# A change to a kernel

A Trainium2 kernel in Tile for eight cores. Each change is traced through the code before it is run; then its result is given, and at the end why.

## The inputs

From the reference program:

~~~python
kernel_name = 'mk_hybrid_d1_jaxref_r4_208a9e'
~~~

The reference program's inputs, by name, type and shape, before any split over the cores:

~~~text
L0_attn_a_x: bfloat16 [4, 2048, 256]
L0_attn_a_w_qkv: bfloat16 [256, 768]
L0_attn_a_w_proj: bfloat16 [256, 256]
L0_attn_a_b_proj: bfloat16 [256]
L0_attn_b_Wq: bfloat16 [256, 256]
L0_attn_b_Wk: bfloat16 [256, 256]
L0_attn_b_Wv: bfloat16 [256, 256]
L0_attn_b_Wo: bfloat16 [256, 256]
L0_ffn_CB: bfloat16 [256, 256]
L0_ffn_SCB: bfloat16 [256]
L0_ffn_bias: bfloat16 [256]
~~~

## The kernel

This version passes the check below. Parts that the changes do not touch are left out, as marked.

~~~python
import numpy as np
import ml_dtypes
import concourse.bass as bass
import concourse.tile as tile
from concourse import mybir
BF = mybir.dt.bfloat16
F32 = mybir.dt.float32
HF = mybir.dt.float16
AF = mybir.ActivationFunctionType
ALU = mybir.AluOpType
AX = mybir.AxisListType
EPS = 1e-5
ALPHA = 16 * 0.0175
BETA = 16 * 36.75
GROUPS = [list(range(8))]
L_MIN, L_MAX = 1e-30, 1e34
RERUN_ABOVE = 0
def input_shard_spec():
    return {}
def _consts():
    eps = float(np.finfo(np.float32).eps)
    idx = np.arange(2048, dtype=np.float32)
# ... lines 23 to 33 left out
    cm = np.zeros((128, 4, 128), np.float32)
# ... lines 35 to 49 left out
def _exact_consts():
    q, j = np.arange(128)[:, None], np.arange(192)[None, :]
    am = np.zeros((16, 128, 192), np.float32)
    for n in range(16):
        t = n * 128 - 32 + j
        am[n] = np.where((j - q >= 0) & (j - q <= 64) & (t >= 0) & (t < 2048), 0.0, -1e30)
    cmk = np.where(np.arange(3968)[None, :] <= np.arange(128)[:, None] + 1920, 0.0, -1e30).astype(np.float32)
    hm = (np.arange(128)[:, None] // 16 == np.arange(8)[None, :]).astype(np.float32)
    b = ml_dtypes.bfloat16
    return am.astype(b), cmk.astype(b), hm, np.eye(128).astype(np.float16)
def _exact_path(tc, ins, out, pos_tok):
# ... lines 61 to 68 left out
    PADDED = 2112
    qa_d = nc.dram_tensor("x_qa", [8192, 256], HF)
    ka_d = nc.dram_tensor("x_ka", [4 * PADDED, 256], HF)
    va_d = nc.dram_tensor("x_va", [4 * PADDED, 256], HF)
    x2_d = nc.dram_tensor("x_x2", [8192, 256], F32)
    qb_d = nc.dram_tensor("x_qb", [8192, 256], HF)
    kb_d = nc.dram_tensor("x_kb", [8192, 256], HF)
    vb_d = nc.dram_tensor("x_vb", [8192, 256], HF)
    from contextlib import ExitStack
    with ExitStack() as ctx:
        ep = lambda **k: ctx.enter_context(tc.tile_pool(**k))
        cst = ep(name="xcst", bufs=1)
        wk = ep(name="xwk", bufs=1)
        pb = ep(name="xpb", bufs=1, space=bass.MemoryType.PSUM)
        pt = ep(name="xpt", bufs=2, space=bass.MemoryType.PSUM)
        idh_t = cst.tile([128, 128], HF, name="x_idh")
        nc.sync.dma_start(out=idh_t[:], in_=id_d[:, :])
        idh = idh_t[:]
        hm = cst.tile([128, 8], F32, name="x_hmt")
        nc.sync.dma_start(out=hm[:], in_=hm_d[:, :])
        cmk = cst.tile([128, 3968], BF, name="x_cmkt")
        nc.sync.dma_start(out=cmk[:], in_=cmk_d[:, :])
        wqkv = cst.tile([128, 2, 768], BF, name="x_wqkv")
        nc.sync.dma_start(out=wqkv[:], in_=ins["L0_attn_a_w_qkv"].rearrange("(t p) n -> p t n", p=128))
        wb = cst.tile([128, 2, 768], BF, name="x_wb")
        for i, nm in enumerate(["L0_attn_b_Wq", "L0_attn_b_Wk", "L0_attn_b_Wv"]):
            nc.sync.dma_start(out=wb[:, :, 256 * i:256 * i + 256], in_=ins[nm].rearrange("(t p) n -> p t n", p=128))
        wp = cst.tile([128, 2, 256], BF, name="x_wp")
        nc.sync.dma_start(out=wp[:], in_=ins["L0_attn_a_w_proj"].rearrange("(t p) n -> p t n", p=128))
        wo = cst.tile([128, 2, 256], BF, name="x_wo")
        nc.sync.dma_start(out=wo[:], in_=ins["L0_attn_b_Wo"].rearrange("(t p) n -> p t n", p=128))
        brow = cst.tile([128, 2, 256], BF, name="x_brow")
        nc.sync.dma_start(out=brow[:, 0, :], in_=ins["L0_attn_a_b_proj"].rearrange("(o n) -> o n", o=1).to_broadcast([128, 256]))
        nc.sync.dma_start(out=brow[:, 1, :], in_=ins["L0_ffn_bias"].rearrange("(o n) -> o n", o=1).to_broadcast([128, 256]))
        cb = cst.tile([128, 2, 256], BF, name="x_cb")
        nc.sync.dma_start(out=cb[:], in_=ins["L0_ffn_CB"].rearrange("(t p) n -> p t n", p=128))
        scb = cst.tile([128, 2], BF, name="x_scb")
        nc.sync.dma_start(out=scb[:], in_=ins["L0_ffn_SCB"].rearrange("(t p) -> p t", p=128))
        scbf = cst.tile([128, 2], F32, name="x_scbf")
        nc.vector.tensor_scalar_mul(scbf[:], scb[:], 1.0 / 127.0)
        cbs = cst.tile([128, 2, 256], HF, name="x_cbs")
        for t in range(2):
            nc.vector.tensor_scalar_mul(cbs[:, t, :], cb[:, t, :], scbf[:, t:t + 1])
        eps_t = cst.tile([128, 1], F32, name="x_eps")
        nc.vector.memset(eps_t[:], EPS)
        zero = cst.tile([32, 256], HF, name="x_zero")
# ... lines 115 to 119 left out
        def transposed(src, name, rows=(128,)):
            n = sum(rows)
            dst = wk.tile([128, 2, n], HF, name=name)
            ps = pt.tile([128, 2, 512], HF, name="x_pt")
            o = 0
            for s, r in zip(src, rows):
                for kt in range(2):
                    nc.tensor.transpose(ps[:, kt, o:o + r], s[:, kt * 128:(kt + 1) * 128], idh[0:r, 0:r])
                o += r
            nc.vector.tensor_copy(out=dst[:], in_=ps[:, :, 0:n])
            return dst
        cbt = cst.tile([128, 2, 256], HF, name="x_cbt")
        ps = pt.tile([128, 2, 2, 128], HF, name="x_pt")
# ... lines 133 to 136 left out
        def layernorm(src, name):
            st = wk.tile([128, 6], F32, name="x_st")
            mv = wk.tile([128, 2], F32, name="x_mv")
            rs = wk.tile([128, 1], F32, name="x_rs")
            yn = wk.tile([128, 256], HF, name=name)
            nc.vector.bn_stats(out=st[:], in_=src)
            nc.vector.bn_aggr(out=mv[:], in_=st[:])
            nc.scalar.activation(rs[:], mv[:, 1:2], AF.Ln, bias=eps_t[:])
            nc.scalar.activation(rs[:], rs[:], AF.Exp, scale=-0.5)
            nc.vector.tensor_scalar(yn[:], src, mv[:, 0:1], rs[:], op0=ALU.subtract, op1=ALU.mult)
            return yn
        def project(yT, w, n, c0=0):
            ps = pt.tile([128, n], F32, name="x_pt")
            for t in range(2):
                nc.tensor.matmul(ps[:], yT[:, t, 0:128], w[:, t, c0:c0 + n], start=t == 0, stop=t == 1)
            return ps
        def ffn(dst, src):
            yn = layernorm(src, "x_ynf")
            yT = transposed([yn[:]], "x_yTf")
            ps = project(yT, cbt, 256)
            tmp = wk.tile([128, 256], F32, name="x_ff")
            nc.vector.tensor_add(tmp[:], src, brow[:, 1, :])
            nc.vector.tensor_add(dst, tmp[:], ps[:])
        def softmax_pv(S, mask, K, scale, v_of, on, head):
            sm = wk.tile([128, K], F32, name="x_sm")
            nc.vector.tensor_add(sm[:], S, mask)
            m = wk.tile([128, 1], F32, name="x_m")
            nc.vector.tensor_reduce(m[:], sm[:], axis=AX.X, op=ALU.max)
            nm = wk.tile([128, 1], F32, name="x_nm")
            nc.vector.tensor_scalar_mul(nm[:], m[:], -scale)
            P = wk.tile([128, K], HF, name="x_P")
            l = wk.tile([128, 1], F32, name="x_l")
            nc.scalar.activation(P[:], sm[:], AF.Exp, bias=nm[:], scale=scale)
            nc.vector.tensor_reduce(l[:], P[:], axis=AX.X, op=ALU.add)
            r = wk.tile([128, 1], F32, name="x_r")
            nc.vector.reciprocal(r[:], l[:])
            nb = (K + 127) // 128
            PT = wk.tile([128, nb, 128], HF, name="x_PT")
            for b0 in range(0, nb, 4):
                ps = pt.tile([128, 4, 128], HF, name="x_pt")
# ... lines 177 to 180 left out
            po = pt.tile([128, 16], F32, name="x_pt")
# ... lines 182 to 185 left out
        with tc.For_i(0, 4, 1) as b:
            with tc.For_i(0, 16, 1) as n:
                xt = wk.tile([128, 256], BF, name="x_xt")
                nc.sync.dma_start(out=xt[:], in_=x[bass.ds(b * 2048 + n * 128, 128), :])
                yT = transposed([layernorm(xt[:], "x_yn")[:]], "x_yT")
                qkv = wk.tile([128, 768], HF, name="x_qkv")
# ... lines 192 to 197 left out
        with tc.For_i(0, 4, 1) as b:
            with tc.For_i(0, 16, 1) as n:
                row = b * 2048 + n * 128
                prow = b * PADDED + n * 128
                q = wk.tile([128, 256], HF, name="x_q")
                k = wk.tile([128, 2, 256], HF, name="x_k")
                v = wk.tile([128, 2, 256], HF, name="x_v")
                xt = wk.tile([128, 256], BF, name="x_xt2")
                am = wk.tile([128, 192], BF, name="x_amt")
                pos = wk.tile([128, 16], BF, name="x_post")
# ... lines 208 to 216 left out
                on = wk.tile([128, 256], HF, name="x_on")
                for h in range(16):
                    qm = wk.tile([128, 128], HF, name="x_qm")
                    nc.vector.tensor_scalar_mul(qm[:], qT[:, h // 8, :], hm[:, h % 8:h % 8 + 1])
                    S = pb.tile([128, 2048], F32, name="x_S")
# ... lines 222 to 225 left out
                x1 = wk.tile([128, 256], F32, name="x_x1")
                nc.vector.tensor_add(x1[:], xt[:], brow[:, 0, :])
                nc.vector.tensor_add(x1[:], x1[:], ps[:])
                x2 = wk.tile([128, 256], F32, name="x_x2t")
# ... lines 230 to 232 left out
                for i, d in enumerate((qb_d, kb_d, vb_d)):
                    ps = project(yT, wb, 256, 256 * i)
                    o = wk.tile([128, 256], HF, name=f"x_o{i}")
# ... lines 236 to 242 left out
        with tc.For_i(0, 4, 1) as b:
            kT = cst.tile([128, 2, 2048], HF, name="x_kTb")
            v = cst.tile([128, 16, 256], HF, name="x_vb_t")
            ks = cst.tile([128, 16, 256], HF, name="x_ks")
# ... lines 247 to 251 left out
            with tc.For_i(0, 16, 1) as n:
                row = b * 2048 + n * 128
                q = wk.tile([128, 256], HF, name="x_qb2")
                x2 = wk.tile([128, 256], F32, name="x_x2b")
# ... lines 256 to 258 left out
                mask = wk.tile([128, 2048], BF, name="x_cmask")
                nc.vector.tensor_copy(out=mask[:], in_=cmk[:, bass.ds(1920 - n * 128, 2048)])
                on = wk.tile([128, 256], HF, name="x_onb")
                for h in range(16):
                    qm = wk.tile([128, 128], HF, name="x_qmb")
                    nc.vector.tensor_scalar_mul(qm[:], qT[:, h // 8, :], hm[:, h % 8:h % 8 + 1])
                    S = pb.tile([128, 2048], F32, name="x_S")
# ... lines 266 to 269 left out
                x3 = wk.tile([128, 256], F32, name="x_x3")
                nc.vector.tensor_add(x3[:], x2[:], ps[:])
                ot = wk.tile([128, 256], BF, name="x_out")
                ffn(ot[:], x3[:])
                nc.sync.dma_start(out=outf[bass.ds(row, 128), :], in_=ot[:])
def kernel(tc: tile.TileContext, ins: dict, outs: list) -> None:
# ... lines 276 to 283 left out
    pid = nc.partition_id()
# ... lines 285 to 287 left out
    with ExitStack() as ctx:
        ep = lambda **k: ctx.enter_context(tc.tile_pool(**k))
        cst = ep(name="cst", bufs=1)
        wk = ep(name="wk", bufs=2)
# ... lines 292 to 295 left out
        w1 = ep(name="w1", bufs=1)
        psS = ep(name="psS", bufs=2, space=bass.MemoryType.PSUM)
        psO = ep(name="psO", bufs=1, space=bass.MemoryType.PSUM)
        psA = ep(name="psA", bufs=1, space=bass.MemoryType.PSUM)
        psM = ep(name="psM", bufs=2, space=bass.MemoryType.PSUM)
        nc.scalar.preload_act_table_set("natural_log_exp_and_others")
        xh, xo = [], []
        def load_x(c, eng):
            h = xin.tile([128, 3, 256], BF, name="xh")
            o = xin.tile([128, 2, 256], BF, name="xo")
# ... lines 306 to 320 left out
        cm = cst.tile([128, 4, 128], BF, name="cm")
        nc.scalar.dma_start(out=cm[:], in_=cm_d[:, :, :])
        wqkv = cst.tile([128, 2, 768], BF, name="wqkv")
        nc.scalar.dma_start(out=wqkv[:], in_=ins["L0_attn_a_w_qkv"].rearrange("(t p) n -> p t n", p=128))
        load_x(0, nc.sync)
        vm = cst.tile([128, 4], F32, name="vm")
        nc.scalar.dma_start(out=vm[:], in_=vm_d[bass.ds(par, 1), :, :].rearrange("o p n -> p (o n)"))
        band = cst.tile([128, 64], BF, name="band")
        nc.sync.dma_start(out=band[:], in_=band_d[:, :])
        load_x(1, nc.sync)
        brow = cst.tile([128, 2, 256], BF, name="brow")
        nc.sync.dma_start(out=brow[:, 0, :], in_=ins["L0_attn_a_b_proj"].rearrange("(o n) -> o n", o=1).to_broadcast([128, 256]))
        nc.sync.dma_start(out=brow[:, 1, :], in_=ins["L0_ffn_bias"].rearrange("(o n) -> o n", o=1).to_broadcast([128, 256]))
        wproj = cst.tile([128, 2, 256], BF, name="wproj")
        nc.sync.dma_start(out=wproj[:], in_=ins["L0_attn_a_w_proj"].rearrange("(t p) n -> p t n", p=128))
        cb = cst.tile([128, 2, 256], BF, name="cb")
        nc.sync.dma_start(out=cb[:], in_=ins["L0_ffn_CB"].rearrange("(t p) n -> p t n", p=128))
        scb = cst.tile([128, 2], BF, name="scb")
        nc.sync.dma_start(out=scb[:], in_=ins["L0_ffn_SCB"].rearrange("(t p) -> p t", p=128))
        wqkvb = cst.tile([128, 3, 2, 128], BF, name="wqkvb")
        for i, nm in enumerate(["L0_attn_b_Wq", "L0_attn_b_Wk", "L0_attn_b_Wv"]):
            nc.sync.dma_start(out=wqkvb[:, i], in_=ins[nm][:, bass.ds(par * 128, 128)].rearrange("(t p) n -> p t n", p=128))
        load_x(2, nc.sync)
        load_x(3, nc.sync)
        wo = cst.tile([128, 4, 256], BF, name="wo")
        nc.gpsimd.memset(wo[:].rearrange("p a n -> p (a n)").bitcast(F32), 0.0)
        for g in range(4):
            nc.sync.dma_start(
                out=wo[32 * g:32 * g + 16, :, :],
                in_=ins["L0_attn_b_Wo"].rearrange("(a g d) n -> g d a n", g=4, d=16)[g],
            )
        ident = cm[:, 0, :]
        idh_t = cst.tile([128, 128], HF, name="idh")
        nc.vector.tensor_copy(out=idh_t[:], in_=ident)
        idh = idh_t[:]
        wbpad = cst.tile([128, 2, 2, 2, 4, 32], BF, name="wbpad")
        nc.gpsimd.memset(wbpad[:].rearrange("p t i u g d -> p (t i u g d)").bitcast(F32), 0.0)
        for t in range(2):
            for i in range(2):
                nc.gpsimd.tensor_copy(
                    out=wbpad[:, t, i, :, :, 0:16].rearrange("p u g d -> p (u g) d"),
                    in_=wqkvb[:, i, t, :].rearrange("p (h d) -> p h d", d=16),
                )
        eps_t = cst.tile([128, 1], F32, name="eps")
        nc.vector.memset(eps_t[:], EPS)
        x2 = cst.tile([128, 4, 2, 256], F32, name="x2")
        qz = [cst.tile([128, 4, 512], HF, name=f"qz{u}") for u in range(2)]
        for q in qz:
            nc.gpsimd.memset(q[:].rearrange("p g t -> p (g t)").bitcast(F32), 0.0)
        kT = cst.tile([128, 2, 2048], HF, name="kT")
        vB = cst.tile([128, 16, 152], HF, name="vB")
        nc.gpsimd.memset(vB[:].rearrange("p k n -> p (k n)").bitcast(F32), 0.0)
        nc.gpsimd.memset(vB[:, :, 0:136].rearrange("p k (h d) -> p k h d", d=17)[:, :, :, 16:17], 1.0)
        lst = cst.tile([128, 256], F32, name="lst")
        ysend = [cst.tile([128, 2, 256], HF, name=f"ysend{c}") for c in range(4)]
        osend = [cst.tile([128, 8, 2, 256], HF, name=f"osend{c}") for c in range(1)] * 4
        fsend = [cst.tile([128, 2, 256], BF, name=f"fsend{c}") for c in range(4)]
        yrecv = [cst.tile([128, 8, 2, 256], HF, name=f"yrecv{c}") for c in range(4)]
        orecv = [cst.tile([128, 8, 2, 256], HF, name=f"orecv{c}") for c in range(2)] + [yrecv[1], yrecv[0]]
        for o in osend[0:1]:
            nc.gpsimd.memset(o[:].rearrange("p s a f -> p (s a f)").bitcast(F32), 0.0)
        ones = cst.tile([128, 128], BF, name="ones")
        nc.vector.memset(ones[:], 1.0)
        flagrecv = cst.tile([128, 8, 8], F32, name="flagrecv")
        frecv = [nc.dram_tensor(f"frecv{c}", [128, 8, 2, 256], BF) for c in range(4)]
        def layernorm(dst, src, n, eng=None):
            T = len(src)
            st = wk3.tile([128, T, 6], F32, name="ln_st", tag="ln_st")
            mv = wk3.tile([128, T, 2], F32, name="ln_mv", tag="ln_mv")
            rs = wk3.tile([128, T], F32, name="ln_rs", tag="ln_rs")
            for i in range(T):
                r = n[i]
                nc.vector.bn_stats(out=st[0:r, i, :], in_=src[i])
            for i in range(T):
                r = n[i]
                nc.vector.bn_aggr(out=mv[0:r, i, :], in_=st[0:r, i, :])
            yield
            groups = []
            for i in range(T):
                if groups and groups[-1][2] == n[i]:
                    groups[-1][1] = i + 1
                else:
                    groups.append([i, i + 1, n[i]])
            for a, b, r in groups:
                nc.scalar.activation(rs[0:r, a:b], mv[0:r, a:b, 1], AF.Ln, bias=eps_t[0:r, :])
            for a, b, r in groups:
                nc.scalar.activation(rs[0:r, a:b], rs[0:r, a:b], AF.Exp, scale=-0.5)
            yield
            for i in range(T):
                r = n[i]
                (eng or nc.vector).tensor_scalar(dst[i], src[i], mv[0:r, i, 0:1], rs[0:r, i:i + 1], op0=ALU.subtract, op1=ALU.mult)
            yield
            if eng is not None:
                yield
        def transposed(dst, src, rows):
            ps = psM.tile([128, 2, 512], HF, name="pm")
            o = 0
            for s, r in zip(src, rows):
                for kt in range(2):
                    nc.tensor.transpose(ps[:, kt, o:o + r], s[:, kt * 128:(kt + 1) * 128], idh[0:r, 0:r])
                o += r
            nc.vector.tensor_copy(out=dst, in_=ps[:, :, 0:o])
        def ffn(dst, src, pool, tag, eng=None):
            srcb = pool.tile([128, 2, 256], F32, name="srcb" + tag)
            for i in range(2):
                nc.gpsimd.tensor_add(srcb[:, i], src[i], brow[:, 1, :])
            yn = pool.tile([128, 2, 256], HF, name="yn_f" + tag)
            yield from layernorm([yn[:, 0], yn[:, 1]], src, [128, 128], eng)
            hT = pool.tile([128, 2, 256], HF, name="hT" + tag)
            transposed(hT[:], [yn[:, 0], yn[:, 1]], [128, 128])
            yield
            for i in range(2):
                ps = psM.tile([128, 256], F32, name="pm")
                for kt in range(2):
                    nc.tensor.matmul(ps[:], hT[:, kt, 128 * i:128 * i + 128], cbt[:, kt, :], start=kt == 0, stop=kt == 1)
                nc.vector.tensor_add(dst[i], srcb[:, i], ps[:])
            yield
        cbt = cst.tile([128, 2, 256], HF, name="cbt")
        def prep_ffn():
            scbf = cst.tile([128, 2], F32, name="scbf")
            nc.vector.tensor_scalar_mul(scbf[:], scb[:], 1.0 / 127.0)
            cbs = cst.tile([128, 2, 256], HF, name="cbs")
            for t in range(2):
                nc.vector.tensor_scalar_mul(cbs[:, t, :], cb[:, t, :], scbf[:, t:t + 1])
            pt = psM.tile([128, 2, 2, 128], HF, name="pm")
            for kt in range(2):
                for nt in range(2):
                    nc.tensor.transpose(pt[:, kt, nt, :], cbs[:, nt, kt * 128:(kt + 1) * 128], idh)
            nc.vector.tensor_copy(out=cbt[:], in_=pt[:].rearrange("p a b n -> p a (b n)"))
        def stage_a(cc, c):
            ramp = c < 2
            h = xh[c]
            yn = wk.tile([128, 3, 256], HF, name="yn")
            rows = [128, 128, 64]
            xb = wk.tile([128, 2, 256], F32, name="xb")
            for i in range(2):
                nc.gpsimd.tensor_add(xb[:, i], xo[c][:, i], brow[:, 0, :])
            yield from layernorm([yn[0:r, i] for i, r in enumerate(rows)], [h[0:r, i] for i, r in enumerate(rows)], rows, None if ramp else nc.gpsimd)
            yT = wk.tile([128, 2, 320], HF, name="yT")
            transposed(yT[:], [yn[0:r, i] for i, r in enumerate(rows)], rows)
            yield
            ka = wk.tile([128, 2, 320], HF, name="ka")
            qa = wk.tile([128, 2, 4, 2, 64], HF, name="qa")
            for T in range(2):
                ps = psM.tile([128, 320], F32, name="pm")
                for t in range(2):
                    nc.tensor.matmul(ps[:], wqkv[:, t, 256 + 128 * T:384 + 128 * T], yT[:, t, :], start=t == 0, stop=t == 1)
                if ramp:
                    nc.scalar.copy(ka[:, T], ps[:])
                else:
                    nc.vector.tensor_copy(out=ka[:, T], in_=ps[:])
                if not ramp:
                    yield
                ps = psM.tile([128, 256], F32, name="pm")
                for t in range(2):
                    nc.tensor.matmul(ps[:], wqkv[:, t, 128 * T:128 * T + 128], yT[:, t, 32:288], start=t == 0, stop=t == 1)
                for e in range(2):
                    if ramp:
                        nc.scalar.mul(qa[:, T, :, e, :], ps[:].rearrange("p (s q) -> p s q", s=4), vm[:, 2 + e:3 + e])
                    else:
                        nc.vector.tensor_scalar_mul(qa[:, T, :, e, :], ps[:].rearrange("p (s q) -> p s q", s=4), vm[:, 2 + e:3 + e])
                yield
            va = wk.tile([128, 4, 16, 17], HF, name="va")
            def v_part(s):
                ps = psM.tile([128, 256], F32, name="pm")
                for t in range(2):
                    nc.tensor.matmul(ps[:], yT[:, t, 64 * s:64 * s + 128], wqkv[:, t, 512:768], start=t == 0, stop=t == 1)
                src = ps[:].rearrange("p (h d) -> p h d", d=16)
                edge = 0 if (c == 0 and s == 0) else 1 if (c == 3 and s == 3) else None
                if edge is None:
                    if ramp:
                        nc.scalar.copy(va[:, s, :, 0:16], src)
                    else:
                        nc.vector.tensor_copy(out=va[:, s, :, 0:16], in_=src)
                    nc.gpsimd.memset(va[:, s, :, 16:17], 1.0)
                else:
                    nc.vector.tensor_scalar_mul(va[:, s, :, 0:16], src, vm[:, edge:edge + 1])
                    nc.vector.tensor_copy(out=va[:, s, :, 16:17], in_=vm[:, edge:edge + 1].unsqueeze(1).to_broadcast([128, 16, 1]))
            Ps = []
            def s_part(sp, gp):
                S = psS.tile([128, 2, 512], F32, name="S")
                for si in range(2):
                    s = 2 * sp + si
                    for T in range(2):
                        for gi in range(2):
                            g = 2 * gp + gi
                            o = (si * 2 + T) * 128
                            nc.tensor.matmul(S[:, gi, o:o + 128], ka[32 * g:32 * g + 32, T, 64 * s:64 * s + 128],
                                             qa[32 * g:32 * g + 32, T, s, :, :].rearrange("p e q -> p (e q)"), start=True, stop=True)
                P = pa_pool.tile([128, 2, 512], BF, name="PA")
                nc.scalar.activation(P[:], S[:], AF.Exp, scale=0.25)
                Ps.append(P)
            def b_part(i):
                for hf, eng in enumerate([nc.vector, nc.vector] if ramp else [nc.gpsimd, nc.gpsimd]):
                    P3 = Ps[i][:, hf, :].rearrange("p (b q) -> p b q", q=64)
                    eng.tensor_mul(P3, P3, band[:].unsqueeze(1).to_broadcast([128, 8, 64]))
            on = wk.tile([128, 2, 256], HF, name="on")
            def pv_part(sp):
                pa = psA.tile([128, 512], F32, name="pa")
                for gp in range(2):
                    for si in range(2):
                        for j in range(4):
                            for gi in range(2):
                                hd = 8 * (j // 2) + 2 * (2 * gp + gi) + j % 2
                                o = (si * 4 + j) * 64
                                nc.tensor.matmul(pa[64 * si:64 * si + 64, hd * 17:hd * 17 + 17], Ps[2 * sp + gp][:, gi, o:o + 64],
                                                 va[:, 2 * sp + si, hd, :], start=True, stop=True)
                o3 = pa[:, 0:272].rearrange("p (h d) -> p h d", d=17)
                lc = lst[:, 32 * c + 16 * sp:32 * c + 16 * sp + 16]
                nc.vector.tensor_copy(out=lc, in_=o3[:, :, 16])
                r = wk.tile([128, 16], F32, name="ra")
                nc.vector.reciprocal(r[:], lc)
                nc.vector.tensor_tensor(on[:, sp].rearrange("p (h d) -> p h d", d=16), o3[:, :, 0:16],
                                        r[:].unsqueeze(2).to_broadcast([128, 16, 16]), op=ALU.mult)
            s_part(0, 0)
            v_part(0)
# ... lines 537 to 548 left out
            b_part(2)
            if not ramp:
                yield
                yield
# ... lines 553 to 555 left out
            yield
            if not ramp:
                yield
                yield
# ... lines 560 to 563 left out
            oT = wk.tile([128, 2, 256], HF, name="oT")
            transposed(oT[:], [on[:, 0], on[:, 1]], [128, 128])
            yield
            x1 = wk.tile([128, 2, 256], F32, name="x1")
            for i in range(2):
                ps = psM.tile([128, 256], F32, name="pm")
                for t in range(2):
                    nc.tensor.matmul(ps[:], oT[:, t, 128 * i:128 * i + 128], wproj[:, t, :], start=t == 0, stop=t == 1)
                nc.vector.tensor_add(x1[:, i], xb[:, i], ps[:])
            yield
            yield from ffn([x2[:, c, 0], x2[:, c, 1]], [x1[:, 0], x1[:, 1]], wk, "", None if ramp else nc.gpsimd)
            yn3 = wk.tile([128, 2, 256], HF, name="yn3")
            yield from layernorm([yn3[:, 0], yn3[:, 1]], [x2[:, c, 0], x2[:, c, 1]], [128, 128], None if ramp else nc.gpsimd)
            transposed(ysend[c][:], [yn3[:, 0], yn3[:, 1]], [128, 128])
            yield
            gather(cc, c, 0, yrecv[c], ysend[c])
            yield
        def gather(cc, c, kind, dst, src):
            sem = cc.sems[kind * 4 + c]
            dst = dst[:, :, :, :]
            if kind == 1:
                inc = cc.remote_dma_broadcast_einops(dst, src[:], remote_sem=sem, rearrange="R p S a f -> S p R a f")
            else:
                inc = cc.remote_dma_broadcast_einops(dst, src[:], remote_sem=sem, repeat="R p a f -> S p R a f")
            cc.wait_inc(sem, inc, acquire=[dst])
        qs = {}
        now = [0]
        sent = {}
        def until(key, lag):
            while key not in sent or now[0] < sent[key] + lag:
                yield
        def qkv_b(c):
            yT = lambda t: yrecv[c][:, bass.ds((pid // 2) * 2, 2), t, :]
            cs = slice(512 * c, 512 * c + 512)
            pos = w1.tile([128, 2, 512], BF, name="pos")
            nc.sync.dma_start(out=pos[:], in_=pq_d[:, :, cs].rearrange("t p n -> p t n"))
            yield
            qT = w1.tile([128, 2, 512], HF, name="qT")
            for u in range(2):
                for i, dst in ((0, qT[:, u, :]), (1, kT[:, u, cs])):
                    ps = psM.tile([128, 512], F32, name="pm")
                    for t in range(2):
                        nc.tensor.matmul(ps[:], wbpad[:, t, i, u].rearrange("p g d -> p (g d)"), yT(t), start=t == 0, stop=t == 1)
                    nc.vector.tensor_add(dst, ps[:], pos[:, i, :])
                    yield
            q2 = w1.tile([128, 2, 512], BF, name="q2")
            for u in range(2):
                nc.gpsimd.tensor_mul(q2[:, u], qT[:, u, :], qT[:, u, :])
            if c == 0:
                mneg = w1.tile([128, 2, 128], BF, name="mneg")
                nc.gpsimd.memset(mneg[:], 0.0)
                for gp in range(2):
                    S = psS.tile([128, 2, 512], F32, name="S")
                    for u in range(2):
                        for gi in range(2):
                            g = 2 * gp + gi
                            nc.tensor.matmul(S[:, gi, 128 * u:128 * u + 128], qT[32 * g:32 * g + 16, u, 0:128],
                                             kT[32 * g:32 * g + 16, u, 0:128], start=True, stop=True)
                    sm = w1.tile([128, 2, 2, 128], F32, name="sm")
                    nc.vector.tensor_tensor(sm[:], S[:, :, 0:256].rearrange("p g (u k) -> p g u k", u=2),
                                            cm[:, 2, :].unsqueeze(1).unsqueeze(1).to_broadcast([128, 2, 2, 128]), op=ALU.add)
                    m = wk.tile([128, 2, 2], F32, name="mred")
                    nc.vector.tensor_reduce(m[:], sm[:], axis=AX.X, op=ALU.max)
                    for gi in range(2):
                        g = 2 * gp + gi
                        nc.vector.tensor_scalar_mul(mneg[:, :, 32 * g + 16], m[:, gi, :], -1.0)
                    yield
            for s in range(4):
                ps = psM.tile([128, 128], F32, name="pm")
                for t in range(2):
                    nc.tensor.matmul(ps[:], yrecv[c][:, bass.ds((pid // 2) * 2 + s // 2, 1), t, 128 * (s % 2):128 * (s % 2) + 128].rearrange("p a f -> p (a f)"), wqkvb[:, 2, t, :], start=t == 0, stop=t == 1)
                nc.vector.tensor_copy(out=vB[:, 4 * c + s, 0:136].rearrange("p (h d) -> p h d", d=17)[:, :, 0:16],
                                      in_=ps[:].rearrange("p (h d) -> p h d", d=16))
                if s == 1:
                    yield
            yield
            q = wk.tile([128, 2, 512], HF, name="qs")
            for u in range(2):
                ps = psM.tile([128, 512], F32, name="pm")
                lo = 128 if c == 0 else 0
                if c == 0:
                    nc.tensor.matmul(ps[:, 0:128], mneg[:, u, :], ident, start=True, stop=True)
                nc.tensor.matmul(ps[:, lo:512], cm[:, 1, :], q2[:, u, lo:512], start=True, stop=True)
                nc.vector.tensor_add(q[:, u], qT[:, u, :], ps[:])
                yield
            qs[c] = q
        def put_q(c, u):
            for g in range(4):
                gs = slice(32 * g, 32 * g + 32)
                nc.vector.tensor_copy(out=qz[u][gs, g, :], in_=qs[c][gs, u, :])
        pend = []
        def flush():
            for c, u, kb, Ps, O in pend:
                lo = max(0, 128 * (kb - 4 * c))
                nkb = 4 * c + 4
                for g in range(4):
                    hd = 17 * (4 * u + g)
                    nc.tensor.matmul(O[32 * g:32 * g + 32, lo:512], vB[:, kb, hd:hd + 32], Ps[g // 2][:, g % 2, lo:512],
                                     start=kb == 0, stop=kb == nkb - 1, tile_position=(0, 32 * g))
                if kb == nkb - 1:
                    finish(c, u, O)
            pend.clear()
        def finish(c, u, O):
            ot = wk.tile([128, 16, 32], F32, name="ot")
            nc.vector.transpose(ot[:].rearrange("p a b -> p (a b)"), O[:])
            lc = lst[:, 128 + 16 * (2 * c + u):144 + 16 * (2 * c + u)]
            (nc.vector if c == 3 else nc.gpsimd).tensor_copy(out=lc, in_=ot[:, :, 16])
            r = wk.tile([128, 16], F32, name="rb")
            nc.vector.reciprocal(r[:], ot[:, :, 16])
            on = wk.tile([128, 16, 32], HF, name="onb")
            nc.vector.tensor_tensor(on[:], ot[:], r[:].unsqueeze(2).to_broadcast([128, 16, 32]), op=ALU.mult)
            ob = w1.tile([128, 512], HF, name="ob")
            nc.vector.transpose(ob[:], on[:].rearrange("p a b -> p (a b)"))
            nc.vector.tensor_copy(out=osend[c][:, bass.ds((pid // 2) * 2, 2), u, :], in_=ob[:].rearrange("p (a f) -> p a f", a=2))
            sent["o", c, u] = now[0]
        def attn_b(c, u):
            nkb = 4 * c + 4
            O = None
            for kb in range(nkb):
                lo = max(0, 128 * (kb - 4 * c))
                first = c == 0 and kb == 0
                Ps = []
                for gp in range(2):
                    S = psS.tile([128, 2, 512], F32, name="S")
                    for gi in range(2):
                        g = 2 * gp + gi
                        nc.tensor.matmul(S[:, gi, lo:512], kT[:, u, 128 * kb:128 * kb + 128],
                                         qz[u][:, g, lo:512], start=True, stop=first is False)
                        if first:
                            nc.tensor.matmul(S[:, gi, 0:128], ident, cm[:, 3, :], start=False, stop=True)
                    P = pp.tile([128, 2, 512], BF, name="P")
                    nc.scalar.activation(P[:, :, lo:512], S[:, :, lo:512], AF.Exp, scale=1.0 / 16)
                    if kb >= 4 * c and not first:
                        nc.gpsimd.affine_select(out=P[:, :, lo:lo + 128], in_=P[:, :, lo:lo + 128], pattern=[[0, 2], [1, 128]],
                                                compare_op=ALU.is_ge, fill=0.0, base=0, channel_multiplier=-1)
                    Ps.append(P)
                    if gp == 1:
                        flush()
                    if kb == nkb - 1 and gp == 1:
                        sent["attn", c, u] = now[0]
                    yield (512 - lo) / 512
                if O is None:
                    O = psO.tile([128, 512], F32, name="po")
                pend.append((c, u, kb, Ps, O))
        def o_gather(cc, c):
            yield from until(("o", c, 1), 3)
            gather(cc, c, 1, orecv[c], osend[c])
        def tail(cc, c):
            x3 = w1.tile([128, 2, 256], F32, name="x3")
            for i in range(2):
                ps = psM.tile([128, 256], F32, name="pm")
                for a in range(4):
                    nc.tensor.matmul(ps[:], orecv[c][:, bass.ds((pid // 2) * 2 + a // 2, 1), a % 2, 128 * i:128 * i + 128].rearrange("p o f -> p (o f)"), wo[:, a, :], start=a == 0, stop=a == 3)
                nc.vector.tensor_add(x3[:, i], x2[:, c, i], ps[:])
                yield
            yield from ffn([fsend[c][:, 0], fsend[c][:, 1]], [x3[:, 0], x3[:, 1]], w1, "t", None if c == 3 else nc.gpsimd)
            yield
            gather(cc, c, 2, frecv[c], fsend[c])
            o4 = out.rearrange("b (c p i t) n -> c b t p i n", c=4, p=2, i=2, t=128)
            for b in range(4):
                nc.sync.dma_start(out=o4[c, b], in_=frecv[c][:, 2 * b:2 * b + 2, :, :])
        def step(g, n=1):
            for _ in range(n):
                if next(g, 1) == 1:
                    return False
            return True
        def drain(*gs):
            for g in gs:
                for _ in g:
                    pass
        def chain(*gs):
            for g in gs:
                yield from g
        def pause(n):
            for _ in range(n):
                yield
        ET = mybir.EngineType
        with tc.collective(replica_groups=GROUPS, sems=13,
                           shared_outs=[t[:] for t in yrecv + orecv[0:2] + [flagrecv]] + [t[:, :, :, :] for t in frecv]) as cc, \
                tc.manual_schedule(engines={ET.PE, ET.Activation, ET.DVE, ET.Pool}):
            def a_chain():
                for c in range(1, 4):
                    yield from stage_a(cc, c)
                    sent["y", c] = now[0]
            def q_chain():
                for c in range(4):
                    yield from until(("y", c), 7)
                    yield from qkv_b(c)
                    if c > 0:
                        yield from until(("attn", c - 1, 0), 0)
                    put_q(c, 0)
                    sent["q", c, 0] = now[0]
                    yield
                    if c > 0:
                        yield from until(("attn", c - 1, 1), 0)
                    put_q(c, 1)
                    sent["q", c, 1] = now[0]
                    yield
            def t_chain():
                for c in range(3):
                    yield from o_gather(cc, c)
                    yield from until(("o", c, 1), 12)
                    yield from tail(cc, c)
            a0, ac, qc, tch = stage_a(cc, 0), a_chain(), q_chain(), t_chain()
            step(a0, 6)
            while step(a0):
                step(ac)
            sent["y", 0] = -7
            step(ac, 5)
            credit = 0.0
            for c in range(4):
                for u in range(2):
                    while ("q", c, u) not in sent:
                        now[0] += 1
                        step(qc)
                        step(ac)
                    for w in attn_b(c, u):
                        now[0] += 1
                        credit += 1.25 * w
                        while credit >= 1:
                            step(ac)
                            credit -= 1
                        step(qc)
                        step(tch)
            flush()
            now[0] += 100
            drain(tch)
            gather(cc, 3, 1, orecv[3], osend[3])
            good = w1.tile([128, 256], F32, name="good")
            nc.vector.tensor_scalar(good[:], lst[:], L_MAX, None, op0=ALU.is_le)
            okm = w1.tile([128, 256], F32, name="okm")
            nc.vector.scalar_tensor_tensor(okm[:], lst[:], L_MIN, good[:], op0=ALU.is_ge, op1=ALU.mult)
            oks = w1.tile([128, 1], F32, name="oks")
            nc.vector.tensor_reduce(oks[:], okm[:], axis=AX.X, op=ALU.min)
            bad = w1.tile([128, 1], BF, name="bad")
            nc.vector.tensor_scalar(bad[:], oks[:], -1.0, 1.0, op0=ALU.mult, op1=ALU.add)
            ps = psM.tile([128, 8], F32, name="pm")
            nc.tensor.matmul(ps[:], ones[:], bad[:].to_broadcast([128, 8]), start=True, stop=True)
            flag = w1.tile([128, 8], F32, name="flag")
            nc.vector.tensor_copy(out=flag[:], in_=ps[:])
            inc = cc.remote_dma_broadcast_einops(flagrecv[:], flag[:], remote_sem=cc.sems[12], repeat="R p f -> S p R f")
            cc.wait_inc(cc.sems[12], inc, acquire=[flagrecv[:]])
            last = tail(cc, 3)
            step(last, 4)
            fsum = w1.tile([128, 1], F32, name="fsum")
            nc.vector.tensor_reduce(fsum[:], flagrecv[:].rearrange("p r f -> p (r f)"), axis=AX.X, op=ALU.max)
            flag_i = cst.tile([128, 1], mybir.dt.int32, name="flag_i")
            nc.vector.tensor_copy(out=flag_i[:], in_=fsum[:])
# ... lines 812 to 816 left out
~~~

## The check

Each version is built for the chip and then run in the instruction-level simulator with its race detector on. The run must end, and the outputs must be finite and agree with the reference within bounds. A version can fail by a data race, a semaphore race, a deadlock, NaN or inf, wrong values, a read of memory that it has not written, or a refusal by the build. The simulator fills memory that was never written with NaN and refuses most reads of bytes that still belong to an earlier tile. Tile gives a tile its slot at its first write; tiles of one tag take their slots in the order in which the code first writes them, while other ready work may be reordered; a deadlock over slots is found when the kernel is built.

## Change 1, to the kernel above

~~~diff
--- before.py
+++ after.py
@@ -372,6 +372,8 @@
         nc.gpsimd.memset(vB[:].rearrange("p k n -> p (k n)").bitcast(F32), 0.0)
         nc.gpsimd.memset(vB[:, :, 0:136].rearrange("p k (h d) -> p k h d", d=17)[:, :, :, 16:17], 1.0)
         lst = cst.tile([128, 256], F32, name="lst")
+        mneg = cst.tile([128, 2, 128], BF, name="mneg")
+        nc.vector.memset(mneg[:], 0.0)
         ysend = [cst.tile([128, 2, 256], HF, name=f"ysend{c}") for c in range(4)]
         osend = [cst.tile([128, 8, 2, 256], HF, name=f"osend{c}") for c in range(1)] * 4
         fsend = [cst.tile([128, 2, 256], BF, name=f"fsend{c}") for c in range(4)]
@@ -394,7 +396,7 @@
             for i in range(T):
                 r = n[i]
                 nc.vector.bn_aggr(out=mv[0:r, i, :], in_=st[0:r, i, :])
-            yield
+            yield 0.42 * T
             groups = []
             for i in range(T):
                 if groups and groups[-1][2] == n[i]:
@@ -405,13 +407,11 @@
                 nc.scalar.activation(rs[0:r, a:b], mv[0:r, a:b, 1], AF.Ln, bias=eps_t[0:r, :])
             for a, b, r in groups:
                 nc.scalar.activation(rs[0:r, a:b], rs[0:r, a:b], AF.Exp, scale=-0.5)
-            yield
+            yield 0.05
             for i in range(T):
                 r = n[i]
                 (eng or nc.vector).tensor_scalar(dst[i], src[i], mv[0:r, i, 0:1], rs[0:r, i:i + 1], op0=ALU.subtract, op1=ALU.mult)
-            yield
-            if eng is not None:
-                yield
+            yield 0.33 * T
         def transposed(dst, src, rows):
             ps = psM.tile([128, 2, 512], HF, name="pm")
             o = 0
@@ -455,7 +455,7 @@
             xb = wk.tile([128, 2, 256], F32, name="xb")
             for i in range(2):
                 nc.gpsimd.tensor_add(xb[:, i], xo[c][:, i], brow[:, 0, :])
-            yield from layernorm([yn[0:r, i] for i, r in enumerate(rows)], [h[0:r, i] for i, r in enumerate(rows)], rows, None if ramp else nc.gpsimd)
+            yield from layernorm([yn[0:r, i] for i, r in enumerate(rows)], [h[0:r, i] for i, r in enumerate(rows)], rows, None)
             yT = wk.tile([128, 2, 320], HF, name="yT")
             transposed(yT[:], [yn[0:r, i] for i, r in enumerate(rows)], rows)
             yield
@@ -571,9 +571,9 @@
                     nc.tensor.matmul(ps[:], oT[:, t, 128 * i:128 * i + 128], wproj[:, t, :], start=t == 0, stop=t == 1)
                 nc.vector.tensor_add(x1[:, i], xb[:, i], ps[:])
             yield
-            yield from ffn([x2[:, c, 0], x2[:, c, 1]], [x1[:, 0], x1[:, 1]], wk, "", None if ramp else nc.gpsimd)
+            yield from ffn([x2[:, c, 0], x2[:, c, 1]], [x1[:, 0], x1[:, 1]], wk, "", None)
             yn3 = wk.tile([128, 2, 256], HF, name="yn3")
-            yield from layernorm([yn3[:, 0], yn3[:, 1]], [x2[:, c, 0], x2[:, c, 1]], [128, 128], None if ramp else nc.gpsimd)
+            yield from layernorm([yn3[:, 0], yn3[:, 1]], [x2[:, c, 0], x2[:, c, 1]], [128, 128], None)
             transposed(ysend[c][:], [yn3[:, 0], yn3[:, 1]], [128, 128])
             yield
             gather(cc, c, 0, yrecv[c], ysend[c])
@@ -591,7 +591,7 @@
         sent = {}
         def until(key, lag):
             while key not in sent or now[0] < sent[key] + lag:
-                yield
+                yield 0
         def qkv_b(c):
             yT = lambda t: yrecv[c][:, bass.ds((pid // 2) * 2, 2), t, :]
             cs = slice(512 * c, 512 * c + 512)
@@ -599,54 +599,49 @@
             nc.sync.dma_start(out=pos[:], in_=pq_d[:, :, cs].rearrange("t p n -> p t n"))
             yield
             qT = w1.tile([128, 2, 512], HF, name="qT")
+            q2 = w1.tile([128, 2, 512], BF, name="q2")
+            qs[c] = wk.tile([128, 2, 512], HF, name="qs")
+            def values():
+                for s in range(4):
+                    ps = psM.tile([128, 128], F32, name="pm")
+                    for t in range(2):
+                        nc.tensor.matmul(ps[:], yrecv[c][:, bass.ds((pid // 2) * 2 + s // 2, 1), t, 128 * (s % 2):128 * (s % 2) + 128].rearrange("p a f -> p (a f)"),
+                                         wqkvb[:, 2, t, :], start=t == 0, stop=t == 1)
+                    nc.vector.tensor_copy(out=vB[:, 4 * c + s, 0:136].rearrange("p (h d) -> p h d", d=17)[:, :, 0:16],
+                                          in_=ps[:].rearrange("p (h d) -> p h d", d=16))
+                    if s == 1:
+                        yield 0.4
+                yield 0.4
             for u in range(2):
                 for i, dst in ((0, qT[:, u, :]), (1, kT[:, u, cs])):
                     ps = psM.tile([128, 512], F32, name="pm")
                     for t in range(2):
                         nc.tensor.matmul(ps[:], wbpad[:, t, i, u].rearrange("p g d -> p (g d)"), yT(t), start=t == 0, stop=t == 1)
                     nc.vector.tensor_add(dst, ps[:], pos[:, i, :])
-                    yield
-            q2 = w1.tile([128, 2, 512], BF, name="q2")
-            for u in range(2):
-                nc.gpsimd.tensor_mul(q2[:, u], qT[:, u, :], qT[:, u, :])
-            if c == 0:
-                mneg = w1.tile([128, 2, 128], BF, name="mneg")
-                nc.gpsimd.memset(mneg[:], 0.0)
-                for gp in range(2):
+                    if i == 0:
+                        (nc.vector if c == 0 else nc.gpsimd).tensor_mul(q2[:, u], qT[:, u, :], qT[:, u, :])
+                    yield 0.6
+                if c == 0:
                     S = psS.tile([128, 2, 512], F32, name="S")
-                    for u in range(2):
-                        for gi in range(2):
-                            g = 2 * gp + gi
-                            nc.tensor.matmul(S[:, gi, 128 * u:128 * u + 128], qT[32 * g:32 * g + 16, u, 0:128],
-                                             kT[32 * g:32 * g + 16, u, 0:128], start=True, stop=True)
+                    for g in range(4):
+                        nc.tensor.matmul(S[:, g % 2, 128 * (g // 2):128 * (g // 2) + 128], qT[32 * g:32 * g + 16, u, 0:128],
+                                         kT[32 * g:32 * g + 16, u, 0:128], start=True, stop=True)
                     sm = w1.tile([128, 2, 2, 128], F32, name="sm")
-                    nc.vector.tensor_tensor(sm[:], S[:, :, 0:256].rearrange("p g (u k) -> p g u k", u=2),
+                    nc.vector.tensor_tensor(sm[:], S[:, :, 0:256].rearrange("p g (h k) -> p g h k", h=2),
                                             cm[:, 2, :].unsqueeze(1).unsqueeze(1).to_broadcast([128, 2, 2, 128]), op=ALU.add)
                     m = wk.tile([128, 2, 2], F32, name="mred")
                     nc.vector.tensor_reduce(m[:], sm[:], axis=AX.X, op=ALU.max)
-                    for gi in range(2):
-                        g = 2 * gp + gi
-                        nc.vector.tensor_scalar_mul(mneg[:, :, 32 * g + 16], m[:, gi, :], -1.0)
-                    yield
-            for s in range(4):
-                ps = psM.tile([128, 128], F32, name="pm")
-                for t in range(2):
-                    nc.tensor.matmul(ps[:], yrecv[c][:, bass.ds((pid // 2) * 2 + s // 2, 1), t, 128 * (s % 2):128 * (s % 2) + 128].rearrange("p a f -> p (a f)"), wqkvb[:, 2, t, :], start=t == 0, stop=t == 1)
-                nc.vector.tensor_copy(out=vB[:, 4 * c + s, 0:136].rearrange("p (h d) -> p h d", d=17)[:, :, 0:16],
-                                      in_=ps[:].rearrange("p (h d) -> p h d", d=16))
-                if s == 1:
-                    yield
-            yield
-            q = wk.tile([128, 2, 512], HF, name="qs")
-            for u in range(2):
+                    nc.vector.tensor_scalar_mul(mneg[:, u, :].rearrange("p (h g d) -> p g h d", h=2, g=2)[:, :, :, 16], m[:], -1.0)
+                if u == 0:
+                    yield from values()
                 ps = psM.tile([128, 512], F32, name="pm")
                 lo = 128 if c == 0 else 0
                 if c == 0:
                     nc.tensor.matmul(ps[:, 0:128], mneg[:, u, :], ident, start=True, stop=True)
                 nc.tensor.matmul(ps[:, lo:512], cm[:, 1, :], q2[:, u, lo:512], start=True, stop=True)
-                nc.vector.tensor_add(q[:, u], qT[:, u, :], ps[:])
-                yield
-            qs[c] = q
+                nc.vector.tensor_add(qs[c][:, u], qT[:, u, :], ps[:])
+                sent["qs", c, u] = now[0]
+                yield 0.6
         def put_q(c, u):
             for g in range(4):
                 gs = slice(32 * g, 32 * g + 32)
@@ -676,6 +671,7 @@
             nc.vector.transpose(ob[:], on[:].rearrange("p a b -> p (a b)"))
             nc.vector.tensor_copy(out=osend[c][:, bass.ds((pid // 2) * 2, 2), u, :], in_=ob[:].rearrange("p (a f) -> p a f", a=2))
             sent["o", c, u] = now[0]
+            clock[1] += 1.7
         def attn_b(c, u):
             nkb = 4 * c + 4
             O = None
@@ -716,7 +712,7 @@
                     nc.tensor.matmul(ps[:], orecv[c][:, bass.ds((pid // 2) * 2 + a // 2, 1), a % 2, 128 * i:128 * i + 128].rearrange("p o f -> p (o f)"), wo[:, a, :], start=a == 0, stop=a == 3)
                 nc.vector.tensor_add(x3[:, i], x2[:, c, i], ps[:])
                 yield
-            yield from ffn([fsend[c][:, 0], fsend[c][:, 1]], [x3[:, 0], x3[:, 1]], w1, "t", None if c == 3 else nc.gpsimd)
+            yield from ffn([fsend[c][:, 0], fsend[c][:, 1]], [x3[:, 0], x3[:, 1]], w1, "t", None)
             yield
             gather(cc, c, 2, frecv[c], fsend[c])
             o4 = out.rearrange("b (c p i t) n -> c b t p i n", c=4, p=2, i=2, t=128)
@@ -749,42 +745,47 @@
                 for c in range(4):
                     yield from until(("y", c), 7)
                     yield from qkv_b(c)
-                    if c > 0:
-                        yield from until(("attn", c - 1, 0), 0)
-                    put_q(c, 0)
-                    sent["q", c, 0] = now[0]
-                    yield
-                    if c > 0:
-                        yield from until(("attn", c - 1, 1), 0)
-                    put_q(c, 1)
-                    sent["q", c, 1] = now[0]
-                    yield
+            def p_chain():
+                for c in range(4):
+                    for u in range(2):
+                        yield from until(("qs", c, u), 0)
+                        if c > 0:
+                            yield from until(("attn", c - 1, u), 0)
+                        put_q(c, u)
+                        sent["q", c, u] = now[0]
+                        yield 0.8
             def t_chain():
                 for c in range(3):
                     yield from o_gather(cc, c)
                     yield from until(("o", c, 1), 12)
                     yield from tail(cc, c)
-            a0, ac, qc, tch = stage_a(cc, 0), a_chain(), q_chain(), t_chain()
+            a0, ac, qc, pc, tch = stage_a(cc, 0), a_chain(), q_chain(), p_chain(), t_chain()
             step(a0, 6)
             while step(a0):
                 step(ac)
             sent["y", 0] = -7
-            step(ac, 5)
-            credit = 0.0
+            step(ac, 4)
+            clock = [0.0, 0.0]
+            def beside(w):
+                now[0] += 1
+                clock[0] += w * 0.97
+                for g in (pc, qc, ac, tch):
+                    if clock[1] > clock[0]:
+                        break
+                    cost = next(g, 0)
+                    clock[1] = max(clock[1], clock[0] - 1.5) + (0.6 if cost is None else cost)
             for c in range(4):
                 for u in range(2):
+                    k = 0
                     while ("q", c, u) not in sent:
                         now[0] += 1
+                        step(pc)
                         step(qc)
-                        step(ac)
+                        k += 1
+                        if k % 2 or c > 0:
+                            step(ac)
                     for w in attn_b(c, u):
-                        now[0] += 1
-                        credit += 1.25 * w
-                        while credit >= 1:
-                            step(ac)
-                            credit -= 1
-                        step(qc)
-                        step(tch)
+                        beside(w)
             flush()
             now[0] += 100
             drain(tch)
~~~

### Trace

1. Hunks in order.
 - `mneg` moves from `w1` into `cst`, [128,2,128] BF, zeroed on DVE.
 - `layernorm` yields 0.42*T, 0.05, 0.33*T; the extra yield for `eng` goes.
 - `stage_a`, `ffn` and `tail` pass None, so normalisation runs on DVE.
 - `until` yields 0.
 - `qkv_b`: `q2` and `qs[c]` are made early, `values()` is nested, `q2` is per u (DVE for c == 0). One `S` per u now holds four g blocks; `mneg` is written through a rearranged view; `sent["qs", c, u]` is new.
 - `finish` adds 1.7 to `clock[1]`.
 - `q_chain` loses `put_q`, and `p_chain` gains it. `beside` replaces the credit loop, in the order pc, qc, ac, tch.

2. Does any new yield equal 1, which `step` reads as the end? `if next(g, 1) == 1`. T=3 gives 1.26, 0.05, 0.99; T=2 gives 0.84, 0.05, 0.66; the others are 0, 0.4, 0.6, 0.8. None equals 1. `beside` uses `next(g, 0)`, so an exhausted chain costs 0. `clock` is assigned before the first `attn_b`, hence before the first `finish`.

3. Who writes `mneg` before its first read? `nc.vector.memset(mneg[:], 0.0)` writes all 256 columns. Then for u the view `(h g d) -> p g h d` at d=16 addresses column 64h+32g+16. With the head group 2h+g that is 32*(2h+g)+16, the old column. `m[:]` is [128,2,2] in (g,h), and `S` puts group g at `[:, g % 2, 128*(g//2)]`, so values and columns match. The matmul on `mneg[:, u, :]` follows in the same step. Indexing is sound.

4. Is the new `S` legal in PSUM? `S` is [128,2,512] F32, so each `S[:, gi, :]` is 2048 bytes, one bank. By hand for u=0:
 - g=0: operands on partitions 0:16, output bank 0, columns 0:128.
 - g=1: partitions 32:48, bank 1, columns 0:128.
 - g=2: partitions 64:80, bank 0, columns 128:256.
 - g=3: partitions 96:112, bank 1, columns 128:256.
 The operand's start partition picks the row tile, so bank 0 receives writes from row tiles 0 and 64, and bank 1 from 32 and 96. All four outputs cover 128 partitions, so the quadrants are the same. In the removed code g was `2 * gp + gi` with a fresh `S` per gp: bank gi of a tile saw one row tile only, twice (u=0 and u=1).

5. Does anything order g=0 against g=2? Both are TensorE instructions in one queue, with only the g=1 matmul between them and no reader or wait; the first reader is `nc.vector.tensor_tensor(sm[:], S[:, :, 0:256]...` after all four. The Trainium skill's TensorE page states that matmuls in distinct row groups run concurrently, starts about 4 ns apart. Each streams 128 columns, at least 53 ns, so g=2 starts while g=0 is still writing. The Trainium skill's PSUM page states that different row tiles may not access one PSUM bank at the same time, that software must order them, and that such writes raise a collision error at 4 or more fp32 columns; here there are 128. Tile gives two TensorE instructions queue order only, which does not cover row tiles. Disjoint columns do not help, since the conflict is per bank and quadrant. `start=True` on each also clears the bank's bits, harmless because nothing accumulates. This is an unordered bank conflict, met in `qkv_b(0)` at u=0 and again at u=1.

6. Does other printed code with partial rows share a bank this way? `s_part` writes `S[:, gi, o:o + 128]` from `ka[32 * g:32 * g + 32, ...]` with g=2*gp+gi and one `S` per gp: bank gi gets row tile 32g only. `flush` varies the column tile, with K=128. So step 4 is a new access kind.

7. Can `attn_b(0,0)` start before its data? `put_q(0,0)` waits on `sent["qs", 0, 0]`, set after `kT[:, 0, cs]`, `values()` and the add. `attn_b(0,1)` waits on qs(0,1), after `kT[:, 1, cs]`. A middle trip, c=2, has the same gates. Closed by `yield from until(("qs", c, u), 0)`.

8. Can `qkv_b` run ahead and stick on `qs`, tag in `wk`, bufs=2? `qs[2]` needs the reads of `qs[0]`: `put_q(0,1)` precedes `attn_b(0,1)`. `qs[3]` needs `put_q(1,1)`, gated on qs(1,1) and attn(0,1), and pc is tried before qc; `qkv_b(3)` comes after `qkv_b(2)` and y3. `qz[u]` is overwritten only after `until(("attn", c - 1, u), 0)`. The `w1` tiles `qT`, `q2`, `pos`, `sm` are used by sequential `qkv_b` calls. No cycle appears.

9. `osend` is one tile four times: can the starved tch issue its gather after `finish(c+1, 0)`?
 - c=0: `finish(0,1)` falls in `attn_b(1,0)` after beat 1; the gather is eligible from beat 4, and `finish(1,0)` comes after beat 1 of `attn_b(1,1)`. With D = clock[1]-clock[0] near 0.5, the 1.7 and two more qc steps leave D near 0.1 at beat 4; pc and ac take beats 5 and 6; about beat 7 ac leaves D below 0 and tch issues it.
 - c=1: `tail(0)` needs about nine steps. An ac step of 0.6 against 0.97 leaves tch about 0.6 steps a beat, so roughly four in `attn_b(1,1)` and eight in the 24 beats of `attn_b(2,0)`.
 - c=2: 24 and 32 beats with ac finished.
 The margin is moderate, and the exact yields of `stage_a` are partly left out.

10. The moved normalisation writes SBUF from DVE, with `yn` read by PE transposes; Tile orders it by data. `q2` on DVE for c == 0 has two SBUF inputs at the same start partition. Both are legal.

11. Forecast. The pacing and slot suspicions close or have margin; the `osend` order is a lesser possibility. The bank conflict of step 5 is in the issue order on every schedule and comes in the first `qkv_b`, before any attention. A race detector that knows row tiles is expected to report it as a PSUM bank conflict between unordered TensorE writes. The residual chance of a pass lies in that check not covering these two matmuls.

Verdict before the run: it fails with a data race (chance of passing: 14 in 100).

### Result

The version failed with a data race.

~~~text
concourse.bass_interp.WorkerRaceCondition: Worker process crashed during simulation: 1 (exit code 1), 2 (exit code 1), 3 (exit code 1), 4 (exit code 1), 5 (exit code 1), 6 (exit code 1), 7 (exit code 1), 8 (exit code 1)
Worker 1 raised bass_rust.PsumBankConflict: PSUM bank conflict (core 0): PE WRITE(S_786) and the earlier PE WRITE(S_786) both use PSUM bank 0, partitions 0-31, and nothing orders them: the earlier instruction is PE instruction #570 and engine PE is only synchronized with PE instructions through #568. PSUM collision: two Tensor Engine matmuls from different row tiles (stationary operands at SBUF partitions 0 and 64, tiling mode 32x128) write the same PSUM bank quadrant (partitions 0-127 and 0-127) without ordering. The PE array runs different row tiles of one tiling mode concurrently; on trn2 t [cut]
Prior Instruction I-787 :  PE Matmult wait:S[DVE_88]>=99 out=[dt.float32@S_786_set:[[1024, 128], [1, 128]]] in=[dt.float16@kT_203_set:[[4096, 16], [1, 128]], dt.float16@qT_772_set:[[1024, 16], [1, 128]]] start_tensor_calc=True stop_tensor_calc=True tile_size=(32, 128) tile_position=(0, 0) ldweights=False  layer=timed_kernel
Current Instruction I-789 :  PE Matmult out=[dt.float32@S_786_set+128:[[1024, 128], [1, 128]]] in=[dt.float16@kT_203_set+262144:[[4096, 16], [1, 128]], dt.float16@qT_772_set+65536:[[1024, 16], [1, 128]]] start_tensor_calc=True stop_tensor_calc=True tile_size=(32, 128) tile_position=(64, 0) ldweights=False  layer=timed_kernel
Prior Instruction Traceback:
File "kernel.py", line 783, in kernel
step(qc)
File "kernel.py", line 723, in step
if next(g, 1) == 1:
File "kernel.py", line 747, in q_chain
yield from qkv_b(c)
File "kernel.py", line 627, in qkv_b
nc.tensor.matmul(S[:, g % 
~~~

## Trying a fix

Steps 4 and 5 found this fault. `S_786` is the u=0 `S`. Prior I-787 is g=0 at row tile 0; current I-789 is g=2 at 64, offset +128, both in bank 0. A repair must give every bank a single row tile.

~~~diff
--- before.py
+++ after.py
@@ -623,11 +623,13 @@
                     yield 0.6
                 if c == 0:
-                    S = psS.tile([128, 2, 512], F32, name="S")
-                    for g in range(4):
-                        nc.tensor.matmul(S[:, g % 2, 128 * (g // 2):128 * (g // 2) + 128], qT[32 * g:32 * g + 16, u, 0:128],
-                                         kT[32 * g:32 * g + 16, u, 0:128], start=True, stop=True)
                     sm = w1.tile([128, 2, 2, 128], F32, name="sm")
-                    nc.vector.tensor_tensor(sm[:], S[:, :, 0:256].rearrange("p g (h k) -> p g h k", h=2),
-                                            cm[:, 2, :].unsqueeze(1).unsqueeze(1).to_broadcast([128, 2, 2, 128]), op=ALU.add)
+                    for gp in range(2):
+                        S = psS.tile([128, 2, 512], F32, name="S")
+                        for gi in range(2):
+                            g = 2 * gp + gi
+                            nc.tensor.matmul(S[:, gi, 0:128], qT[32 * g:32 * g + 16, u, 0:128],
+                                             kT[32 * g:32 * g + 16, u, 0:128], start=True, stop=True)
+                        nc.vector.tensor_tensor(sm[:, :, gp, :], S[:, :, 0:128],
+                                                cm[:, 2, :].unsqueeze(1).to_broadcast([128, 2, 128]), op=ALU.add)
                     m = wk.tile([128, 2, 2], F32, name="mred")
                     nc.vector.tensor_reduce(m[:], sm[:], axis=AX.X, op=ALU.max)
~~~

Each `S` now gives bank `gi` one matmul, so only one row tile writes a bank before its reader. `sm` keeps its (g, h, k) layout, so the reduce and the `mneg` columns still match. Both `psS` slots are used, each released by its own add, with no yield between, and PSUM stays at eight banks. The remaining risk is a second fault that the early stop hid, above all the single `osend` tile under the new pacing, or slots in left-out pools. Chance of passing: 80 in 100.

The patched version passed the check.

The pass confirms that one fresh `S` per `gp` ends the reported conflict and that no further fault shows in the check; the patched version was not run on a chip. The patch cures the fault. It gives up the change's single `S` and single mask add per u, and keeps the per-u split. "A repair must give every bank a single row tile" is too strong: a real wait between the two writes would also order them.

## Why change 1 failed

The deciding rule comes from the Trainium skill's PSUM page: different row tiles may not write one bank at the same time, and software must order them. Before the change each `gp` took a fresh `S`, and bank gi received only row tile 32*(2*gp+gi), once per u. The page measured error 1004 for such writes at 4 or more fp32 columns into one bank and quadrant; here there are 128, so a chip is exposed as well (this kernel on a chip: not run).

The trace in hindsight. Steps 4 and 5 decided it. One sentence of step 3 is false, though harmless: at u=0 `yield from values()`, with its two yields, stands between the write of `mneg[:, u, :]` and the matmul that reads it, so that matmul follows in the same step only at u=1; the write still precedes the read in the code. In step 11, "before any attention" holds for `attn_b` only, since `while step(a0)` has already issued the attention of `stage_a(cc, 0)`. The result settles the doubt left in step 11, whether the check covers these two matmuls: it does. Step 9, the moderate margin on the single `osend` tile, rested on an estimate of pacing and on yields partly left out; the failing run stopped in `qkv_b` and says nothing about it. The patched version leaves `osend` and the pacing alone and passed, so the check did not object to that reuse there.

To carry over. When a change packs several small-K matmuls into one PSUM tile, list for each bank the start partitions of the operands written to it; two different row tiles of one tiling mode in one bank and quadrant need an ordering other than the TensorE queue, even at disjoint columns.
